# First full version of the ViT tower: patch embedding, gated scan attention and a top-2 mixture of experts with hand-placed SBUF and hand-written semaphores

A Trainium2 kernel in raw Bass, reviewed for correctness before it was run.

## The reference

~~~python
import numpy as np
import jax
import jax.numpy as jnp
def _softmax(x, axis=-1):
    return jax.nn.softmax(x, axis=axis)
def _gelu(x):
    return jax.nn.gelu(x, approximate=True)
def _silu(x):
    return jax.nn.silu(x)
def _sigmoid(x):
    return jax.nn.sigmoid(x)
def _layernorm(x, axis=-1, eps=1e-05):
    m = jnp.mean(x, axis=axis, keepdims=True)
    v = jnp.var(x, axis=axis, keepdims=True)
    return (x - m) / jnp.sqrt(v + eps)
def _scatter_add(tgt, idx, src, axis=0):
    return tgt.at[idx].add(src)
def _segment_sum(src, seg, n):
    return jax.ops.segment_sum(src, seg, n)
kernel_name = 'mk_vit_tower_d1_tok_img1024_r4_a7ff59'
def setup_inputs(seed: int=0):
    np.random.seed(seed)
    _w = jnp.asarray
    def _rec_inputs():
        import jax
        import jax.numpy as jnp
        _rk = jax.random.key(seed)
        x = -0.000222058 + 0.999998 * jax.random.normal(jax.random.fold_in(_rk, 1), (64, 3, 64, 64), jnp.float32)
        return x
    x = _rec_inputs()
    def _L0_tok_setup():
        import jax, jax.numpy as jnp
        import numpy as np
        P = 16
        C = 3
        D = 256
        def _patchify(x, p):
            B, Cc, H, W = x.shape
            gh, gw = (H // p, W // p)
            x = x.reshape(B, Cc, gh, p, gw, p)
            x = x.transpose(0, 2, 4, 1, 3, 5)
            return x.reshape(B, gh * gw, Cc * p * p)
        key = jax.random.key(seed)
        k1, k2, k3, k4, k5 = jax.random.split(key, 5)
        patch_dim = C * P * P
        s1 = 1.0 / np.sqrt(patch_dim)
        s2 = 1.0 / np.sqrt(D)
        return {'x': jax.random.normal(k1, (32, C, 128, 128), dtype=jnp.float32), 'W1': jax.random.uniform(k2, (patch_dim, D), jnp.float32, -s1, s1), 'b1': jax.random.uniform(k3, (D,), jnp.float32, -s1, s1), 'W2': jax.random.uniform(k4, (D, D), jnp.float32, -s2, s2), 'b2': jax.random.uniform(k5, (D,), jnp.float32, -s2, s2)}
    _L0_tok_all = _L0_tok_setup()
    _L0_tok_in = {k: v for k, v in _L0_tok_all.items() if k in ('W1', 'b1', 'W2', 'b2')}
    del _L0_tok_all
    def _L0_attn_setup():
        import jax, jax.numpy as jnp
        import numpy as np
        import math
        B_SZ, L, D, S = (4, 1024, 256, 64)
        def _blelloch_exclusive_scan(a, b):
            def combine(p, q):
                pa, pb = p
                qa, qb = q
                return (pa * qa, pa * qb + pb)
            _, b_inc = jax.lax.associative_scan(combine, (a, b), axis=1)
            return jnp.concatenate([jnp.zeros_like(b_inc[:, :1]), b_inc[:, :-1]], axis=1)
        key = jax.random.key(seed)
        k0, k1, k2, k3 = jax.random.split(key, 4)
        x = jax.random.normal(k0, (B_SZ, L, D), dtype=jnp.float32)
        B_w = jax.random.normal(k1, (S, D), dtype=jnp.float32) * (1.0 / math.sqrt(D))
        C_w = jax.random.normal(k2, (D, S), dtype=jnp.float32) * (1.0 / math.sqrt(S))
        gate_w = jax.random.normal(k3, (D, D), dtype=jnp.float32) * (1.0 / math.sqrt(D))
        gate_b = jnp.zeros((D,), dtype=jnp.float32)
        log_decay = jnp.full((D,), math.log(0.9), dtype=jnp.float32)
        return {'x': x, 'B_w': B_w, 'C_w': C_w, 'gate_w': gate_w, 'gate_b': gate_b, 'log_decay': log_decay}
    _L0_attn_all = _L0_attn_setup()
    _L0_attn_in = {k: v for k, v in _L0_attn_all.items() if k in ('B_w', 'C_w', 'gate_w', 'gate_b', 'log_decay')}
    del _L0_attn_all
    def _L0_ffn_setup():
        import jax, jax.numpy as jnp
        import numpy as np
        key = jax.random.key(seed)
        ks = jax.random.split(key, 6)
        B, L, D, E = (4, 512, 256, 4)
        H = 4 * D
        x = jax.random.normal(ks[0], (B, L, D), dtype=jnp.float32)
        rW1 = jax.random.normal(ks[1], (D, 2 * D), dtype=jnp.float32) * (2.0 / D) ** 0.5
        rb1 = jnp.zeros((2 * D,), dtype=jnp.float32)
        rW2 = jax.random.normal(ks[2], (2 * D, E), dtype=jnp.float32) * (2.0 / (2 * D)) ** 0.5
        rb2 = jnp.zeros((E,), dtype=jnp.float32)
        We1 = jax.random.normal(ks[3], (E, D, H), dtype=jnp.float32) * (2.0 / D) ** 0.5
        be1 = jnp.zeros((E, H), dtype=jnp.float32)
        We2 = jax.random.normal(ks[4], (E, H, D), dtype=jnp.float32) * (2.0 / H) ** 0.5
        be2 = jnp.zeros((E, D), dtype=jnp.float32)
        return {'x': x, 'rW1': rW1, 'rb1': rb1, 'rW2': rW2, 'rb2': rb2, 'We1': We1, 'be1': be1, 'We2': We2, 'be2': be2}
    _L0_ffn_all = _L0_ffn_setup()
    _L0_ffn_in = {k: v for k, v in _L0_ffn_all.items() if k in ('rW1', 'rb1', 'rW2', 'rb2', 'We1', 'be1', 'We2', 'be2')}
    del _L0_ffn_all
    return {'x': x, 'L0_tok_W1': _L0_tok_in['W1'], 'L0_tok_b1': _L0_tok_in['b1'], 'L0_tok_W2': _L0_tok_in['W2'], 'L0_tok_b2': _L0_tok_in['b2'], 'L0_attn_B_w': _L0_attn_in['B_w'], 'L0_attn_C_w': _L0_attn_in['C_w'], 'L0_attn_gate_w': _L0_attn_in['gate_w'], 'L0_attn_gate_b': _L0_attn_in['gate_b'], 'L0_attn_log_decay': _L0_attn_in['log_decay'], 'L0_ffn_rW1': _L0_ffn_in['rW1'], 'L0_ffn_rb1': _L0_ffn_in['rb1'], 'L0_ffn_rW2': _L0_ffn_in['rW2'], 'L0_ffn_rb2': _L0_ffn_in['rb2'], 'L0_ffn_We1': _L0_ffn_in['We1'], 'L0_ffn_be1': _L0_ffn_in['be1'], 'L0_ffn_We2': _L0_ffn_in['We2'], 'L0_ffn_be2': _L0_ffn_in['be2']}
def reference(x, L0_tok_W1, L0_tok_b1, L0_tok_W2, L0_tok_b2, L0_attn_B_w, L0_attn_C_w, L0_attn_gate_w, L0_attn_gate_b, L0_attn_log_decay, L0_ffn_rW1, L0_ffn_rb1, L0_ffn_rW2, L0_ffn_rb2, L0_ffn_We1, L0_ffn_be1, L0_ffn_We2, L0_ffn_be2):
    import jax
    import jax.numpy as jnp
    def _L0_tok_ref(x, W1, b1, W2, b2):
        import jax, jax.numpy as jnp
        import numpy as np
        P = 16
        C = 3
        D = 256
        def _patchify(x, p):
            B, Cc, H, W = x.shape
            gh, gw = (H // p, W // p)
            x = x.reshape(B, Cc, gh, p, gw, p)
            x = x.transpose(0, 2, 4, 1, 3, 5)
            return x.reshape(B, gh * gw, Cc * p * p)
        patches = _patchify(x, P)
        h = jax.nn.silu(jnp.einsum('blk,kd->bld', patches, W1) + b1)
        return jnp.einsum('bld,de->ble', h, W2) + b2
    def _L0_attn_ref(x, B_w, C_w, gate_w, gate_b, log_decay):
        import jax, jax.numpy as jnp
        import numpy as np
        import math
        B_SZ, L, D, S = (4, 1024, 256, 64)
        def _blelloch_exclusive_scan(a, b):
            def combine(p, q):
                pa, pb = p
                qa, qb = q
                return (pa * qa, pa * qb + pb)
            _, b_inc = jax.lax.associative_scan(combine, (a, b), axis=1)
            return jnp.concatenate([jnp.zeros_like(b_inc[:, :1]), b_inc[:, :-1]], axis=1)
        Bu = jnp.einsum('bld,sd->bls', x, B_w)
        Bu_proj = jnp.einsum('bls,ds->bld', Bu, C_w)
        decay = jax.nn.sigmoid(log_decay)
        a = jnp.broadcast_to(decay, Bu_proj.shape)
        h = _blelloch_exclusive_scan(a, Bu_proj)
        gate = jax.nn.sigmoid(jnp.einsum('bld,ed->ble', x, gate_w) + gate_b)
        return gate * h
    def _L0_ffn_ref(x, rW1, rb1, rW2, rb2, We1, be1, We2, be2):
        import jax, jax.numpy as jnp
        import numpy as np
        E = We1.shape[0]
        top_k = min(2, E)
        rh = jax.nn.gelu(x @ rW1 + rb1, approximate=False)
        router_logits = rh @ rW2 + rb2
        router_probs = jax.nn.softmax(router_logits, axis=-1)
        expert_weights, expert_indices = jax.lax.top_k(router_probs, top_k)
        one_hot = jax.nn.one_hot(expert_indices, E, dtype=x.dtype)
        token_mask = one_hot.sum(axis=2)
        combine_w = (one_hot * expert_weights[..., None]).sum(axis=2)
        out = jnp.zeros_like(x)
        for e in range(E):
            xi = x * token_mask[..., e:e + 1]
            h = jax.nn.gelu(xi @ We1[e] + be1[e], approximate=False)
            yo = h @ We2[e] + be2[e]
            out = out + yo * combine_w[..., e:e + 1]
        return out
    h = _L0_tok_ref(x, L0_tok_W1, L0_tok_b1, L0_tok_W2, L0_tok_b2)
    h = h + _L0_attn_ref(_layernorm(h, axis=-1), L0_attn_B_w, L0_attn_C_w, L0_attn_gate_w, L0_attn_gate_b, L0_attn_log_decay)
    h = h + _L0_ffn_ref(_layernorm(h, axis=-1), L0_ffn_rW1, L0_ffn_rb1, L0_ffn_rW2, L0_ffn_rb2, L0_ffn_We1, L0_ffn_be1, L0_ffn_We2, L0_ffn_be2)
    return h
_drawn_inputs = setup_inputs
def setup_inputs(seed=0):
    import zlib
    import numpy as np
    out = dict(_drawn_inputs(seed))
    spreads = {'L0_attn_gate_b': (0.0, 0.1),
     'L0_attn_log_decay': (-0.10536051541566849, 0.2),
     'L0_ffn_rb1': (0.0, 0.1),
     'L0_ffn_rb2': (0.0, 0.1),
     'L0_ffn_be1': (0.0, 0.1),
     'L0_ffn_be2': (0.0, 0.1)}
    factors = {}
    for name, (base, spread) in spreads.items():
        noise = np.random.default_rng([zlib.crc32(name.encode()), seed]).standard_normal(out[name].shape)
        drawn = base * np.exp(spread * noise) if base else spread * noise
        out[name] = jnp.asarray(drawn.astype(out[name].dtype))
    for name, factor in factors.items():
        out[name] = (out[name] * factor).astype(out[name].dtype)
    return out
~~~

## The kernel

A first version; none has passed the check yet.

The kernel runs the whole tower on one core, with every SBUF buffer at a fixed offset and every cross-engine order written as a semaphore. Large matmuls use float32r hi/lo splits in three passes to keep near-fp32 accuracy at float32r speed. The router's top-2 choice is turned into at most 19 single-expert tiles of 128 slots. A software-pipelined loop gathers rows, applies the expert MLP and scatter-adds weighted results onto the residual already stored in `out`.

~~~python
import concourse.bass as bass
from concourse import mybir
TOKENS, D, KP, S, R, E, HID = 1024, 256, 768, 64, 512, 4, 1024
SEQ = 16
P = 128
G = TOKENS // P
HT = TOKENS // 2
DC, KC, RC, HC = D // P, KP // P, R // P, HID // P
TOPK = 2
NT = (TOPK * TOKENS + E * (P - 1)) // P
NTP = NT + 1
EPS = 1e-5
C_IDENT, C_IOTA, C_TRI, C_ONES = 0, 128, 256, 384
C_THR19 = 512
C_IOTA20 = C_THR19 + NT
C_THR8 = C_IOTA20 + NTP
C_TOK1 = C_THR8 + G
C_PAD = C_TOK1 + G
C_TRI4 = C_PAD + 1
C_RESET = C_TRI4 + E * E
C_NEGHALF = C_RESET + E * G
C_COLS = C_NEGHALF + G
V_B1, V_GB, V_LD, V_RB1, V_RW2 = 0, DC, 2 * DC, 3 * DC, 3 * DC + RC
V_COLS = V_RW2 + RC * E
def tower(nc, xT, w1, w2, b2, bw, cw, gw, rw1, rb2, we1, be1, we2, be2, vecs, consts, out):
    f32, f32r, i32 = mybir.dt.float32, mybir.dt.float32r, mybir.dt.int32
    ALU = mybir.AluOpType
    ACT = mybir.ActivationFunctionType
    AX = mybir.AxisListType
    BASE = 16512
    KB = 1024
    def place(name, shape, at, dt=f32):
        return nc.alloc_sbuf_tensor_at(name, [P] + shape, dt, offset=BASE + int(at * KB))
    w1e_hi = place("w1e_hi", [E, DC, HID], 0, f32r)
    w1e_raw = place("w1e_raw", [E, DC, HID], 32)
    w1e_lo = place("w1e_lo", [E, DC, HID], 32, f32r)
    w2e_hi = place("w2e_hi", [E, HC, D], 64, f32r)
    w2e_raw = place("w2e_raw", [E, HC, D], 96)
    w2e_lo = place("w2e_lo", [E, HC, D], 96, f32r)
    x_hi = place("x_hi", [KC, TOKENS], 64, f32r)
    w1_hi = place("w1_hi", [KC, D], 88, f32r)
    x_raw = place("x_raw", [KC, TOKENS], 96)
    x_lo = place("x_lo", [KC, TOKENS], 96, f32r)
    w1_raw = place("w1_raw", [KC, D], 120)
    w1_lo = place("w1_lo", [KC, D], 120, f32r)
    scan_out = place("scan_out", [DC, TOKENS], 64)
    bu_hi = place("bu_hi", [TOKENS], 80, f32r)
    bu_lo = place("bu_lo", [TOKENS], 84, f32r)
    gate = place("gate", [DC, TOKENS], 88)
    rh = place("rh", [RC, TOKENS], 64)
    be1_bc = place("be1_bc", [E, HID], 128)
    be2_bc = place("be2_bc", [E, D], 144)
    b2_bc = place("b2_bc", [D], 148)
    cst = place("cst", [C_COLS], 149)
    vec = place("vec", [V_COLS], 151.75)
    rb2_bc = place("rb2_bc", [E], 151.875)
    decay = place("decay", [DC], 151.90625)
    stats = place("stats", [G, 6], 151.9375)
    mv = place("mv", [G, 2], 152.125)
    veps = place("veps", [G], 152.1875)
    rstd = place("rstd", [G], 152.21875)
    e_of_tile = place("e_of_tile", [NTP], 152.25, i32)
    gather_idx = place("gather_idx", [NTP], 152.34375, i32)
    scatter_idx = place("scatter_idx", [NTP], 152.4375, i32)
    slot_w = place("slot_w", [NTP], 152.53125)
    rw1_hi = place("rw1_hi", [DC, R], 152.75, f32r)
    rw1_raw = place("rw1_raw", [DC, R], 156.75)
    rw1_lo = place("rw1_lo", [DC, R], 156.75, f32r)
    gw_hi = place("gw_hi", [DC, D], 160.75, f32r)
    gw_raw = place("gw_raw", [DC, D], 162.75)
    gw_lo = place("gw_lo", [DC, D], 162.75, f32r)
    w2_hi = place("w2_hi", [DC, D], 164.75, f32r)
    w2_raw = place("w2_raw", [DC, D], 166.75)
    w2_lo = place("w2_lo", [DC, D], 166.75, f32r)
    cw_hi = place("cw_hi", [D], 168.75, f32r)
    cw_raw = place("cw_raw", [D], 169.75)
    cw_lo = place("cw_lo", [D], 169.75, f32r)
    bw_st = place("bw_st", [DC, 2 * S], 170.75, f32r)
    bw_raw = place("bw_raw", [DC, S], 206.75)
    h = place("h", [G, D], 171.75)
    xn = place("xn", [G, D], 179.75)
    h1_hi = place("h1_hi", [DC, TOKENS], 187.75, f32r)
    h1_raw = place("h1_raw", [DC, TOKENS], 195.75)
    h1_lo = place("h1_lo", [DC, TOKENS], 195.75, f32r)
    xT_hi = place("xT_hi", [DC, TOKENS], 187.75, f32r)
    xT_lo = place("xT_lo", [DC, TOKENS], 195.75, f32r)
    scan_a = place("scan_a", [DC, HT], 64 + 8)
    zero = place("zero", [D], 205.75)
    RT = 152.75
    lg = place("lg", [G, E], RT)
    lmax = place("lmax", [G], RT + .125)
    lsum = place("lsum", [G], RT + .15625)
    lrec = place("lrec", [G], RT + .1875)
    ex = place("ex", [G, E], RT + .25)
    pr = place("pr", [G, E], RT + .375)
    beats = place("beats", [G, E, E], RT + .5)
    ties = place("ties", [G, E, E], RT + 1)
    rank = place("rank", [G, E], RT + 1.5)
    mask = place("mask", [E, G], RT + 1.625)
    incl = place("incl", [E, G], RT + 1.75)
    full = place("full", [E, G], RT + 1.875)
    ntile = place("ntile", [E], RT + 2)
    tincl = place("tincl", [E], RT + 2.03125)
    tstart = place("tstart", [E], RT + 2.0625)
    reach = place("reach", [NTP, E - 1], RT + 2.125)
    e_f = place("e_f", [NTP], RT + 2.375)
    pos = place("pos", [E, G], RT + 2.5)
    selpos = place("selpos", [E, G], RT + 2.625)
    isb = place("isb", [E, G], RT + 2.75)
    isa = place("isa", [E, G], RT + 2.875)
    psum2 = place("psum2", [G], RT + 3)
    pos2 = place("pos2", [2, G], RT + 3.0625)
    slot2 = place("slot2", [2, G], RT + 3.125)
    w2s = place("w2s", [2, G], RT + 3.1875)
    hi2 = place("hi2", [2 * G], RT + 3.25)
    lo2 = place("lo2", [2 * G], RT + 3.3125)
    vals = place("vals", [2 * G, 3], RT + 3.375)
    wtmp = place("wtmp", [E, G], RT + 3.5625)
    thr_ge = place("thr_ge", [2 * G, NT], RT + 3.75)
    oh_hi = place("oh_hi", [2 * G, NTP], RT + 5)
    tab_rhs = place("tab_rhs", [2 * G, 3, NTP], RT + 6.25, f32r)
    oh_lo = place("oh_lo", [2 * G, P], RT + 10, f32r)
    tab = place("tab", [3, NTP], RT + 18)
    padz = place("padz", [NTP], RT + 18.25)
    y = place("y", [2, D], 171.75)
    y_w = place("y_w", [2, D], 173.75)
    xg_hi = place("xg_hi", [2, DC, P], 175.75, f32r)
    xg_lo = place("xg_lo", [2, DC, P], 177.75, f32r)
    hpre = place("hpre", [2, HID], 179.75)
    hT_hi = place("hT_hi", [2, HC, P], 187.75, f32r)
    hT_raw = place("hT_raw", [2, HC, P], 195.75)
    hT_lo = place("hT_lo", [2, HC, P], 195.75, f32r)
    xg = place("xg", [2, D], 203.75)
    xn_rows = nc.dram_tensor("xn_rows", [TOKENS, D], f32, kind="Internal").ap()
    bank = [nc.alloc_psum_tensor(f"bank{i}", [P, 512], f32) for i in range(8)]
    def sem(name):
        return nc.alloc_semaphore(name)
    x_in = [sem(f"x_in{k}") for k in range(KC)]
    small_in, mid_in, be_in = sem("small_in"), sem("mid_in"), sem("be_in")
    w1e_in = [sem(f"w1e_in{e}") for e in range(E)]
    w2e_in = [sem(f"w2e_in{e}") for e in range(E)]
    x_hi_ok, x_ok = sem("x_hi_ok"), sem("x_ok")
    wsm_hi_ok, wsm_ok = sem("wsm_hi_ok"), sem("wsm_ok")
    w1e_hi_ok, w1e_ok = sem("w1e_hi_ok"), sem("w1e_ok")
    w2e_hi_ok, w2e_ok = sem("w2e_hi_ok"), sem("w2e_ok")
    embed_done, silu_done, h1_ok = sem("embed_done"), sem("silu_done"), sem("h1_ok")
    tok_done, h_ok = sem("tok_done"), sem("h_ok")
    veps_ok, rstd_ok, xn_ok = sem("veps_ok"), sem("rstd_ok"), sem("xn_ok")
    xnT_done, xT_hi_ok, xT_ok = sem("xnT_done"), sem("xT_hi_ok"), sem("xT_ok")
    bu_done, bu_hi_ok, bu_ok = sem("bu_done"), sem("bu_hi_ok"), sem("bu_ok")
    gate_done, gate_ok, decay_ok = sem("gate_done"), sem("gate_ok"), sem("decay_ok")
    c_done, attn_ok, attnT_done, h2_ok = sem("c_done"), sem("attn_ok"), sem("attnT_done"), sem("h2_ok")
    router_done, rh_ok, logits_done = sem("router_done"), sem("rh_ok"), sem("logits_done")
    shifted_ok, exp_ok, mask_ok, counts_done = sem("shifted_ok"), sem("exp_ok"), sem("mask_ok"), sem("counts_done")
    onehot_ok, table_done, emap_ok, idx_ok = sem("onehot_ok"), sem("table_done"), sem("emap_ok"), sem("idx_ok")
    xn_stored, h2_stored, zero_ok = sem("xn_stored"), sem("h2_stored"), sem("zero_ok")
    gathered = [sem("gathered0"), sem("gathered1")]
    xgT_done, xg_hi_ok, xg_ok = sem("xgT_done"), sem("xg_hi_ok"), sem("xg_ok")
    up_done, hpre_ok, hT_done = sem("up_done"), sem("hpre_ok"), sem("hT_done")
    gelu_ok, hT_ok, down_done = sem("gelu_ok"), sem("hT_ok"), sem("down_done")
    y_ok, yw_ok, scattered = sem("y_ok"), sem("yw_ok"), sem("scattered")
    dve_step = sem("dve_step")
    ident = cst[:, C_IDENT:C_IDENT + P]
    def half(k):
        return slice(k * HT, (k + 1) * HT)
    def rows(g):
        return slice(g * P, (g + 1) * P)
    def bf(ap):
        return ap.bitcast(f32)
    FULL = range(4, 18)
    with nc.Block() as block:
        @block.sync
        def _(sp):
            for k in range(KC):
                sp.dma_start(x_raw[:, k, :], xT[k, :, :]).then_inc(x_in[k], 16)
                sp.dma_start(w1_raw[:, k, :], w1[k * P:(k + 1) * P, :]).then_inc(x_in[k], 16)
            for e in range(E):
                sp.dma_start(w1e_raw[:, e], we1[e].rearrange("(c p) n -> p c n", p=P)).then_inc(w1e_in[e], 16)
            sp.dma_start(be1_bc[:, :, :], be1.partition_broadcast(P)).then_inc(be_in, 16)
            sp.dma_start(be2_bc[:, :, :], be2.partition_broadcast(P)).then_inc(be_in, 16)
            sp.wait_ge(embed_done, 2 * DC)
            for e in range(E):
                sp.dma_start(w2e_raw[:, e], we2[e].rearrange("(c p) n -> p c n", p=P)).then_inc(w2e_in[e], 16)
            sp.wait_ge(zero_ok, 1)
            sp.dma_start(out[TOKENS:TOKENS + P, :], zero[:, :]).then_inc(h2_stored, 16)
            for k in range(2):
                gs = slice(4 * k, 4 * k + 4)
                sp.wait_ge(h2_ok, 4 * (k + 1))
                sp.dma_start(out[half(k), :].rearrange("(g p) n -> p g n", p=P), h[:, gs, :]).then_inc(h2_stored, 16)
                sp.wait_ge(xn_ok, G + 4 * (k + 1))
                sp.dma_start(xn_rows[half(k), :].rearrange("(g p) n -> p g n", p=P), xn[:, gs, :]).then_inc(xn_stored, 16)
        @block.gpsimd
        def _(pool):
            pool.dma_start(vec[:, :], vecs[:, :]).then_inc(small_in, 16)
            pool.dma_start(cst[:, :], consts[:, :]).then_inc(small_in, 16)
            pool.dma_start(b2_bc[:, :], b2.partition_broadcast(P)).then_inc(small_in, 16)
            pool.dma_start(rb2_bc[:, :], rb2.partition_broadcast(P)).then_inc(small_in, 16)
            pool.dma_start(w2_raw[:, :, :], w2.rearrange("(c p) n -> p c n", p=P)).then_inc(small_in, 16)
            pool.dma_start(bw_raw[:, :, :], bw.rearrange("(c p) n -> p c n", p=P)).then_inc(mid_in, 16)
            pool.dma_start(cw_raw[0:S, :], cw[:, :]).then_inc(mid_in, 16)
            pool.dma_start(cw_raw[S:2 * S, :], cw[:, :]).then_inc(mid_in, 16)
            pool.dma_start(gw_raw[:, :, :], gw.rearrange("(c p) n -> p c n", p=P)).then_inc(mid_in, 16)
            pool.dma_start(rw1_raw[:, :, :], rw1.rearrange("(c p) n -> p c n", p=P)).then_inc(mid_in, 16)
            nc.gpsimd.memset(zero[:, :], 0.0).then_inc(zero_ok, 1)
            def inverse_deviation(n):
                k = n % 2
                pool.wait_ge(veps_ok, n + 1)
                nc.gpsimd.tensor_tensor(rstd[:, 4 * k:4 * k + 4], veps[:, 4 * k:4 * k + 4],
                                        cst[:, C_NEGHALF:C_NEGHALF + 4], ALU.pow).then_inc(rstd_ok, 1)
            def low_part(e):
                pool.wait_ge(w1e_hi_ok, e + 1)
                nc.gpsimd.tensor_tensor(w1e_lo[:, e], w1e_raw[:, e], bf(w1e_hi[:, e]), ALU.subtract).then_inc(w1e_ok, 1)
            pool.wait_ge(small_in, 80)
            inverse_deviation(0)
            inverse_deviation(1)
            low_part(0)
            low_part(1)
            inverse_deviation(2)
            inverse_deviation(3)
            low_part(2)
            low_part(3)
            pool.wait_ge(idx_ok, 1)
            pool.wait_ge(xn_stored, 32)
            def gather(j):
                if j >= NT:
                    return
                if j >= 2:
                    pool.wait_ge(gathered[j % 2], 16 * (j // 2))
                    pool.wait_ge(xgT_done, j - 1)
                nc.gpsimd.indirect_dma_start(
                    out=xg[:, j % 2, :], out_offset=None, in_=xn_rows[:, :],
                    in_offset=bass.IndirectOffsetOnAxis(ap=gather_idx[:, j:j + 1], axis=0),
                ).then_inc(gathered[j % 2], 16)
            for j in range(5):
                gather(j)
            pool.wait_ge(h2_stored, 48)
            for j in range(NT):
                gather(j + 5)
                if j >= 1:
                    pool.wait_ge(scattered, 16 * j)
                pool.wait_ge(yw_ok, j + 1)
                nc.gpsimd.indirect_dma_start(
                    out=out[:, :], out_offset=bass.IndirectOffsetOnAxis(ap=scatter_idx[:, j:j + 1], axis=0),
                    in_=y_w[:, j % 2, :], in_offset=None, compute_op=ALU.add,
                ).then_inc(scattered, 16)
            pool.wait_ge(scattered, 16 * NT)
        @block.scalar
        def _(act):
            def hi_part(dst, src, done):
                nc.scalar.activation(dst, src, ACT.Copy).then_inc(done, 1)
            for k in range(KC):
                act.wait_ge(x_in[k], 32)
                nc.scalar.activation(w1_hi[:, k, :], w1_raw[:, k, :], ACT.Copy)
                hi_part(x_hi[:, k, :], x_raw[:, k, :], x_hi_ok)
            act.wait_ge(small_in, 80)
            hi_part(w2_hi[:, :, :], w2_raw[:, :, :], wsm_hi_ok)
            act.wait_ge(mid_in, 80)
            hi_part(bw_st[:, :, 0:S], bw_raw[:, :, :], wsm_hi_ok)
            hi_part(gw_hi[:, :, :], gw_raw[:, :, :], wsm_hi_ok)
            hi_part(cw_hi[:, :], cw_raw[:, :], wsm_hi_ok)
            hi_part(rw1_hi[:, :, :], rw1_raw[:, :, :], wsm_hi_ok)
            for k in range(2):
                for oc in range(DC):
                    act.wait_ge(embed_done, k * DC + oc + 1)
                    b = bank[k * DC + oc]
                    nc.scalar.activation(h1_raw[:, oc, half(k)], b[:, :], ACT.Silu, bias=vec[:, V_B1 + oc:V_B1 + oc + 1])
                    nc.scalar.activation(h1_hi[:, oc, half(k)], b[:, :], ACT.Silu,
                                         bias=vec[:, V_B1 + oc:V_B1 + oc + 1]).then_inc(silu_done, 1)
            nc.scalar.activation(decay[:, :], vec[:, V_LD:V_LD + DC], ACT.Sigmoid).then_inc(decay_ok, 1)
            def w1e_high(e):
                act.wait_ge(w1e_in[e], 16)
                hi_part(w1e_hi[:, e], w1e_raw[:, e], w1e_hi_ok)
            w1e_high(0)
            w1e_high(1)
            for k in range(2):
                for c in range(DC):
                    act.wait_ge(xnT_done, k * DC + c + 1)
                    hi_part(xT_hi[:, c, half(k)], bank[k * DC + c][:, :], xT_hi_ok)
            for k in range(2):
                act.wait_ge(bu_done, k + 1)
                hi_part(bu_hi[:, half(k)], bank[4 + k][:, :], bu_hi_ok)
                for oc in range(DC):
                    act.wait_ge(gate_done, k * DC + oc + 1)
                    nc.scalar.activation(gate[:, oc, half(k)], bank[6 + oc][:, :], ACT.Sigmoid,
                                         bias=vec[:, V_GB + oc:V_GB + oc + 1]).then_inc(gate_ok, 1)
            w1e_high(2)
            w1e_high(3)
            for k in range(2):
                for c in range(DC):
                    act.wait_ge(xnT_done, 4 + k * DC + c + 1)
                    hi_part(xT_hi[:, c, half(k)], bank[k * DC + c][:, :], xT_hi_ok)
            act.wait_ge(attnT_done, G)
            for n in range(2 * RC):
                k, rc = divmod(n, RC)
                act.wait_ge(router_done, n + 1)
                nc.scalar.activation(rh[:, rc, half(k)], bank[4 + n % 4][:, :], ACT.Gelu,
                                     bias=vec[:, V_RB1 + rc:V_RB1 + rc + 1]).then_inc(rh_ok, 1)
            act.wait_ge(shifted_ok, 1)
            nc.scalar.activation(ex[:, :, :], lg[:, :, :], ACT.Exp).then_inc(exp_ok, 1)
            act.wait_ge(logits_done, 2)
            for e in range(E):
                act.wait_ge(w2e_in[e], 16)
                hi_part(w2e_hi[:, e], w2e_raw[:, e], w2e_hi_ok)
            def xg_high(j, par):
                act.wait_ge(xgT_done, j + 1)
                hi_part(xg_hi[:, par], bank[3][:, 0:D].rearrange("p (c t) -> p c t", c=DC), xg_hi_ok)
            def gelu(j, par, first):
                for n in range(2):
                    act.wait_ge(hT_done, 2 * j + n + 1)
                    if not first and n == 0:
                        act.wait_ge(down_done, j - 1)
                    src = bank[6 + n][:, :].rearrange("p (c t) -> p c t", t=P)
                    nc.scalar.activation(hT_raw[:, par, 4 * n:4 * n + 4], src, ACT.Gelu)
                    nc.scalar.activation(hT_hi[:, par, 4 * n:4 * n + 4], src, ACT.Gelu).then_inc(gelu_ok, 1)
            def weigh(j, par, first):
                act.wait_ge(y_ok, j + 1)
                if not first:
                    act.wait_ge(scattered, 16 * (j - 1))
                nc.scalar.activation(y_w[:, par, :], y[:, par, :], ACT.Copy,
                                     scale=slot_w[:, bass.ds(j, 1)]).then_inc(yw_ok, 1)
            def step(i, par, lo=True):
                if lo or i + 1 < NT:
                    xg_high(i + 1, 1 - par)
                gelu(i - 1, 1 - par, False)
                weigh(i - 2, par, False)
            xg_high(0, 0)
            xg_high(1, 1)
            xg_high(2, 0)
            gelu(0, 0, True)
            xg_high(3, 1)
            gelu(1, 1, True)
            weigh(0, 0, True)
            xg_high(4, 0)
            gelu(2, 0, False)
            weigh(1, 1, True)
            with act.Fori(FULL.start, FULL.stop, 2) as i:
                step(i, 0)
                step(i + 1, 1)
            for i in range(FULL.stop, NT + 2):
                if i - 1 < NT:
                    gelu(i - 1, (i - 1) % 2, False)
                weigh(i - 2, i % 2, False)
        @block.vector
        def _(dve):
            steps = [0]
            V = nc.vector
            def then(ins):
                steps[0] += 1
                ins.then_inc(dve_step, 1)
                dve.wait_ge(dve_step, steps[0])
            def lo_part(dst, src, hi, done):
                V.tensor_tensor(dst, src, bf(hi), ALU.subtract).then_inc(done, 1)
            for k in range(KC):
                dve.wait_ge(x_hi_ok, k + 1)
                V.tensor_tensor(w1_lo[:, k, :], w1_raw[:, k, :], bf(w1_hi[:, k, :]), ALU.subtract)
                lo_part(x_lo[:, k, :], x_raw[:, k, :], x_hi[:, k, :], x_ok)
            dve.wait_ge(wsm_hi_ok, 1)
            lo_part(w2_lo[:, :, :], w2_raw[:, :, :], w2_hi[:, :, :], wsm_ok)
            for k in range(2):
                for oc in range(DC):
                    dve.wait_ge(silu_done, k * DC + oc + 1)
                    lo_part(h1_lo[:, oc, half(k)], h1_raw[:, oc, half(k)], h1_hi[:, oc, half(k)], h1_ok)
            dve.wait_ge(wsm_hi_ok, 5)
            lo_part(bw_st[:, :, S:2 * S], bw_raw[:, :, :], bw_st[:, :, 0:S], wsm_ok)
            lo_part(gw_lo[:, :, :], gw_raw[:, :, :], gw_hi[:, :, :], wsm_ok)
            lo_part(cw_lo[:, :], cw_raw[:, :], cw_hi[:, :], wsm_ok)
            def normalise(n):
                k = n % 2
                gs = range(4 * k, 4 * k + 4)
                for g in gs:
                    last = V.bn_stats(stats[:, g, :], h[:, g, :])
                then(last)
                for g in gs:
                    last = V.bn_aggr(mv[:, g, :], stats[:, g, :])
                then(last)
                V.tensor_scalar(veps[:, 4 * k:4 * k + 4], mv[:, 4 * k:4 * k + 4, 1], EPS, None,
                                ALU.add).then_inc(veps_ok, 1)
                dve.wait_ge(rstd_ok, n + 1)
                for g in gs:
                    V.tensor_scalar(xn[:, g, :], h[:, g, :], mv[:, g, 0:1], rstd[:, g:g + 1], ALU.subtract,
                                    ALU.mult).then_inc(xn_ok, 1)
            def xT_low(n):
                k = n % 2
                for c in range(DC):
                    dve.wait_ge(xT_hi_ok, n * DC + c + 1)
                    lo_part(xT_lo[:, c, half(k)], bank[k * DC + c][:, :], xT_hi[:, c, half(k)], xT_ok)
            for k in range(2):
                for g in range(4 * k, 4 * k + 4):
                    dve.wait_ge(tok_done, g + 1)
                    ins = V.tensor_tensor(h[:, g, :], bank[4 + g % 4][:, 0:D], b2_bc[:, :], ALU.add)
                    ins.then_inc(h_ok, 1)
                dve.wait_ge(h_ok, 4 * (k + 1))
                normalise(k)
            for k in range(2):
                xT_low(k)
            then(V.memset(scan_a[:, :, :], 1.0))
            then(V.memset(scan_a[:, :, :].rearrange("p c (b t) -> p c b t", t=SEQ)[:, :, :, 0:1], 0.0))
            dve.wait_ge(decay_ok, 1)
            for c in range(DC):
                last = V.tensor_scalar(scan_a[:, c, :], scan_a[:, c, :], decay[:, c:c + 1], None, ALU.mult)
            then(last)
            for k in range(2):
                dve.wait_ge(bu_hi_ok, k + 1)
                lo_part(bu_lo[:, half(k)], bank[4 + k][:, :], bu_hi[:, half(k)], bu_ok)
                for oc in range(DC):
                    n = k * DC + oc
                    dve.wait_ge(c_done, n + 1)
                    then(V.tensor_tensor_scan(scan_out[:, oc, half(k)], scan_a[:, oc, :], bank[n][:, :], 0.0,
                                              ALU.mult, ALU.add))
                    dve.wait_ge(gate_ok, n + 1)
                    gv = gate[:, oc, half(k)].rearrange("p (b t) -> p b t", t=SEQ)
                    sv = scan_out[:, oc, half(k)].rearrange("p (b t) -> p b t", t=SEQ)
                    V.tensor_tensor(gv[:, :, 1:SEQ], gv[:, :, 1:SEQ], sv[:, :, 0:SEQ - 1], ALU.mult)
                    V.memset(gv[:, :, 0:1], 0.0).then_inc(attn_ok, 1)
            lo_part(rw1_lo[:, :, :], rw1_raw[:, :, :], rw1_hi[:, :, :], wsm_ok)
            for k in range(2):
                for g in range(4 * k, 4 * k + 4):
                    dve.wait_ge(attnT_done, g + 1)
                    V.tensor_tensor(h[:, g, :], bank[4 + g % 4][:, 0:D], h[:, g, :], ALU.add).then_inc(h2_ok, 1)
                dve.wait_ge(h2_ok, 4 * (k + 1))
                normalise(2 + k)
            for k in range(2):
                xT_low(2 + k)
            def up(ap, n):
                return ap.unsqueeze(2).broadcast_to([P, ap.shape[1], n])
            def lead(ap, n):
                return ap.unsqueeze(1).broadcast_to([P, n, ap.shape[1]])
            def ge(ap):
                return ap.rearrange("p e g -> p g e")
            dve.wait_ge(logits_done, 2)
            then(V.tensor_tensor(lg[:, :, :], bank[0][:, 0:G * E].rearrange("p (g e) -> p g e", e=E),
                                 lead(rb2_bc[:, :], G), ALU.add))
            then(V.tensor_reduce(lmax[:, :], lg[:, :, :], AX.X, ALU.max))
            V.tensor_tensor(lg[:, :, :], lg[:, :, :], up(lmax[:, :], E), ALU.subtract).then_inc(shifted_ok, 1)
            dve.wait_ge(exp_ok, 1)
            then(V.tensor_reduce(lsum[:, :], ex[:, :, :], AX.X, ALU.add))
            then(V.reciprocal(lrec[:, :], lsum[:, :]))
            then(V.tensor_tensor(pr[:, :, :], ex[:, :, :], up(lrec[:, :], E), ALU.mult))
            pj = pr[:, :, :].unsqueeze(2).broadcast_to([P, G, E, E])
            pe_ = pr[:, :, :].unsqueeze(3).broadcast_to([P, G, E, E])
            V.tensor_tensor(beats[:, :, :, :], pj, pe_, ALU.is_gt)
            then(V.tensor_tensor(ties[:, :, :, :], pj, pe_, ALU.is_equal))
            t4 = ties[:, :, :, :].rearrange("p g e j -> p g (e j)")
            b4 = beats[:, :, :, :].rearrange("p g e j -> p g (e j)")
            then(V.tensor_tensor(t4, t4, lead(cst[:, C_TRI4:C_TRI4 + E * E], G), ALU.mult))
            then(V.tensor_tensor(b4, b4, t4, ALU.add))
            then(V.tensor_reduce(rank[:, :, :], beats[:, :, :, :], AX.X, ALU.add))
            V.tensor_scalar(ge(mask[:, :, :]), rank[:, :, :], TOPK - 0.5, None, ALU.is_lt).then_inc(mask_ok, 1)
            dve.wait_ge(counts_done, 1)
            below = bank[1][:, 0:E * G].rearrange("p (e g) -> p e g", g=G)
            whole = bank[1][:, E * G:2 * E * G]
            flat = lambda t: t[:, :, :].rearrange("p e g -> p (e g)")
            then(V.tensor_tensor_scan(flat(incl), cst[:, C_RESET:C_RESET + E * G], whole, 0.0, ALU.mult, ALU.add))
            then(V.tensor_tensor(full[:, :, :], incl[:, :, G - 1:G].broadcast_to([P, E, G]),
                                 lead(cst[:, C_THR8:C_THR8 + G], E), ALU.is_gt))
            then(V.tensor_reduce(ntile[:, :], full[:, :, :], AX.X, ALU.add))
            then(V.tensor_tensor_scan(tincl[:, :], cst[:, C_ONES:C_ONES + E], ntile[:, :], 0.0, ALU.mult, ALU.add))
            then(V.tensor_tensor(tstart[:, :], tincl[:, :], ntile[:, :], ALU.subtract))
            then(V.tensor_tensor(reach[:, :, :], up(cst[:, C_IOTA20:C_IOTA20 + NTP], E - 1),
                                 lead(tstart[:, 1:E], NTP), ALU.is_ge))
            then(V.tensor_reduce(e_f[:, :], reach[:, :, :], AX.X, ALU.add))
            V.tensor_copy(e_of_tile[:, :], e_f[:, :]).then_inc(emap_ok, 1)
            then(V.tensor_tensor(flat(incl), flat(incl), whole, ALU.subtract))
            then(V.tensor_tensor(incl[:, :, :], incl[:, :, :], below, ALU.add))
            then(V.scalar_tensor_tensor(pos[:, :, :], up(tstart[:, :], G), float(P), incl[:, :, :], ALU.mult, ALU.add))
            then(V.scalar_tensor_tensor(selpos[:, :, :], pos[:, :, :], 1.0, mask[:, :, :], ALU.add, ALU.mult))
            V.tensor_reduce(pos2[:, 1, :], ge(selpos[:, :, :]), AX.X, ALU.max)
            then(V.tensor_reduce(psum2[:, :], ge(selpos[:, :, :]), AX.X, ALU.add))
            V.tensor_tensor(pos2[:, 0, :], psum2[:, :], pos2[:, 1, :], ALU.subtract)
            then(V.tensor_tensor(isb[:, :, :], selpos[:, :, :], lead(pos2[:, 1, :], E), ALU.is_equal))
            then(V.tensor_tensor(isa[:, :, :], mask[:, :, :], isb[:, :, :], ALU.subtract))
            then(V.tensor_tensor(isb[:, :, :], isb[:, :, :], pr[:, :, :].rearrange("p g e -> p e g"), ALU.mult))
            then(V.tensor_tensor(isa[:, :, :], isa[:, :, :], pr[:, :, :].rearrange("p g e -> p e g"), ALU.mult))
            V.tensor_reduce(w2s[:, 0, :], ge(isa[:, :, :]), AX.X, ALU.add)
            then(V.tensor_reduce(w2s[:, 1, :], ge(isb[:, :, :]), AX.X, ALU.add))
            w2f = w2s[:, :, :].rearrange("p a g -> p (a g)")
            p2f = pos2[:, :, :].rearrange("p a g -> p (a g)")
            s2f = slot2[:, :, :].rearrange("p a g -> p (a g)")
            then(V.tensor_scalar(s2f, p2f, -1.0, None, ALU.add))
            then(V.tensor_tensor(thr_ge[:, :, :], up(s2f, NT), lead(cst[:, C_THR19:C_THR19 + NT], 2 * G), ALU.is_ge))
            then(V.tensor_reduce(hi2[:, :], thr_ge[:, :, :], AX.X, ALU.add))
            V.scalar_tensor_tensor(lo2[:, :], hi2[:, :], -float(P), s2f, ALU.mult, ALU.add)
            then(V.tensor_tensor(oh_hi[:, :, :], up(hi2[:, :], NTP), lead(cst[:, C_IOTA20:C_IOTA20 + NTP], 2 * G),
                                 ALU.is_equal))
            for a in range(2):
                V.tensor_copy(vals[:, a * G:(a + 1) * G, 0], cst[:, C_TOK1:C_TOK1 + G])
            then(V.tensor_copy(vals[:, :, 1].bitcast(f32r), w2f))
            then(V.tensor_tensor(vals[:, :, 2], w2f, vals[:, :, 1], ALU.subtract))
            V.tensor_tensor(tab_rhs[:, :, :, :], oh_hi[:, :, :].unsqueeze(2).broadcast_to([P, 2 * G, 3, NTP]),
                            vals[:, :, :].unsqueeze(3).broadcast_to([P, 2 * G, 3, NTP]), ALU.mult)
            V.tensor_tensor(oh_lo[:, :, :], lead(cst[:, C_IOTA:C_IOTA + P], 2 * G), up(lo2[:, :], P),
                            ALU.is_equal).then_inc(onehot_ok, 1)
            dve.wait_ge(table_done, 1)
            then(V.tensor_copy(tab[:, :, :], bank[2][:, 0:3 * NTP].rearrange("p (k j) -> p k j", k=3)))
            V.tensor_tensor(slot_w[:, :], tab[:, 1, :], tab[:, 2, :], ALU.add)
            V.tensor_scalar(gather_idx[:, :], tab[:, 0, :], -1.0, 0.0, ALU.add, ALU.max)
            then(V.tensor_scalar(padz[:, :], tab[:, 0, :], 0.0, cst[:, C_PAD:C_PAD + 1], ALU.is_equal, ALU.mult))
            V.scalar_tensor_tensor(scatter_idx[:, :], tab[:, 0, :], -1.0, padz[:, :], ALU.add,
                                   ALU.add).then_inc(idx_ok, 1)
            for e in range(E):
                dve.wait_ge(w2e_hi_ok, e + 1)
                lo_part(w2e_lo[:, e], w2e_raw[:, e], w2e_hi[:, e], w2e_ok)
            dve.wait_ge(be_in, 32)
            dve.wait_ge(emap_ok, 1)
            def evacuate(i, par, first):
                e = dve.value_load(e_of_tile[0:1, bass.ds(i, 1)], min_val=0, max_val=E - 1)
                for n in range(2):
                    dve.wait_ge(up_done, 2 * i + n + 1)
                    if not first:
                        dve.wait_ge(hT_done, 2 * i - 3 + n)
                    V.tensor_tensor(hpre[:, par, n * 512:(n + 1) * 512], bank[4 + n][:, :],
                                    be1_bc[:, bass.ds(e, 1), n * 512:(n + 1) * 512].squeeze(1), ALU.add).then_inc(hpre_ok, 1)
            def xg_low(j, par):
                dve.wait_ge(xg_hi_ok, j + 1)
                lo_part(xg_lo[:, par], bank[3][:, 0:D].rearrange("p (c t) -> p c t", c=DC), xg_hi[:, par], xg_ok)
            def split(j, par):
                for n in range(2):
                    dve.wait_ge(gelu_ok, 2 * j + n + 1)
                    s = slice(4 * n, 4 * n + 4)
                    lo_part(hT_lo[:, par, s], hT_raw[:, par, s], hT_hi[:, par, s], hT_ok)
            def result(j, par, first):
                e = dve.value_load(e_of_tile[0:1, bass.ds(j, 1)], min_val=0, max_val=E - 1)
                dve.wait_ge(down_done, j + 1)
                if not first:
                    dve.wait_ge(yw_ok, j - 1)
                V.tensor_tensor(y[:, par, :], bank[par][:, 0:D],
                                be2_bc[:, bass.ds(e, 1), :].squeeze(1), ALU.add).then_inc(y_ok, 1)
            def step(i, par):
                evacuate(i, par, False)
                xg_low(i + 1, 1 - par)
                split(i - 1, 1 - par)
                result(i - 2, par, False)
            xg_low(0, 0)
            for i in range(4):
                evacuate(i, i % 2, i < 2)
                xg_low(i + 1, (i + 1) % 2)
                if i >= 1:
                    split(i - 1, (i - 1) % 2)
                if i >= 2:
                    result(i - 2, i % 2, i - 2 < 2)
            with dve.Fori(FULL.start, FULL.stop, 2) as i:
                step(i, 0)
                step(i + 1, 1)
            for i in range(FULL.stop, NT + 2):
                if i < NT:
                    evacuate(i, i % 2, False)
                if i - 1 < NT:
                    split(i - 1, (i - 1) % 2)
                result(i - 2, i % 2, False)
        @block.tensor
        def _(pe):
            T = nc.tensor
            def three(dst, st_hi, st_lo, mv_hi, mv_lo, first, last):
                T.matmul(dst, st_hi, mv_hi, start=first, stop=False)
                T.matmul(dst, st_hi, mv_lo, start=False, stop=False)
                return T.matmul(dst, st_lo, mv_hi, start=False, stop=last)
            for k in range(KC):
                pe.wait_ge(x_ok, k + 1)
                for hf in range(2):
                    for oc in range(DC):
                        o = slice(oc * P, (oc + 1) * P)
                        ins = three(bank[hf * DC + oc][:, :], w1_hi[:, k, o], w1_lo[:, k, o],
                                    x_hi[:, k, half(hf)], x_lo[:, k, half(hf)], k == 0, k == KC - 1)
                        if k == KC - 1:
                            ins.then_inc(embed_done, 1)
            pe.wait_ge(wsm_ok, 1)
            for g in range(G):
                pe.wait_ge(h1_ok, DC * (g // 4 + 1))
                if g >= 4:
                    pe.wait_ge(h_ok, g - 3)
                for c in range(DC):
                    ins = three(bank[4 + g % 4][:, 0:D], h1_hi[:, c, rows(g)], h1_lo[:, c, rows(g)],
                                w2_hi[:, c, :], w2_lo[:, c, :], c == 0, c == DC - 1)
                ins.then_inc(tok_done, 1)
            def transpose_xn(n):
                k = n % 2
                for c in range(DC):
                    for g in range(4 * k, 4 * k + 4):
                        pe.wait_ge(xn_ok, (n // 2) * G + g + 1)
                        ins = T.transpose(bank[k * DC + c][:, rows(g % 4)], xn[:, g, c * P:(c + 1) * P], ident)
                    ins.then_inc(xnT_done, 1)
            transpose_xn(0)
            transpose_xn(1)
            pe.wait_ge(wsm_ok, 4)
            for k in range(2):
                pe.wait_ge(xT_ok, DC * (k + 1))
                pe.wait_ge(h_ok, G)
                dst = bank[4 + k][:, :]
                for c in range(DC):
                    T.matmul(dst, bw_st[:, c, :], xT_hi[:, c, half(k)], start=c == 0, stop=False)
                    ins = T.matmul(dst, bw_st[:, c, :], xT_lo[:, c, half(k)], start=False, stop=c == DC - 1)
                ins.then_inc(bu_done, 1)
                for oc in range(DC):
                    o = slice(oc * P, (oc + 1) * P)
                    if k == 1:
                        pe.wait_ge(gate_ok, oc + 1)
                    for c in range(DC):
                        ins = three(bank[6 + oc][:, :], gw_hi[:, c, o], gw_lo[:, c, o],
                                    xT_hi[:, c, half(k)], xT_lo[:, c, half(k)], c == 0, c == DC - 1)
                    ins.then_inc(gate_done, 1)
                pe.wait_ge(bu_ok, k + 1)
                for oc in range(DC):
                    o = slice(oc * P, (oc + 1) * P)
                    three(bank[k * DC + oc][:, :], cw_hi[:, o], cw_lo[:, o], bu_hi[:, half(k)], bu_lo[:, half(k)],
                          True, True).then_inc(c_done, 1)
            pe.wait_ge(gate_ok, 2 * DC)
            for g in range(G):
                pe.wait_ge(attn_ok, DC * (g // 4 + 1))
                if g >= 4:
                    pe.wait_ge(h2_ok, g - 3)
                for c in range(DC):
                    ins = T.transpose(bank[4 + g % 4][:, c * P:(c + 1) * P], gate[:, c, rows(g)], ident)
                ins.then_inc(attnT_done, 1)
            transpose_xn(2)
            transpose_xn(3)
            pe.wait_ge(wsm_ok, 5)
            for n in range(2 * RC):
                k, rc = divmod(n, RC)
                pe.wait_ge(xT_ok, 2 * DC + DC * (k + 1))
                pe.wait_ge(h2_ok, G)
                if n >= 4:
                    pe.wait_ge(rh_ok, n - 3)
                o = slice(rc * P, (rc + 1) * P)
                for c in range(DC):
                    ins = three(bank[4 + n % 4][:, :], rw1_hi[:, c, o], rw1_lo[:, c, o],
                                xT_hi[:, c, half(k)], xT_lo[:, c, half(k)], c == 0, c == DC - 1)
                ins.then_inc(router_done, 1)
            for g in range(G):
                pe.wait_ge(rh_ok, RC * (g // 4 + 1))
                for rc in range(RC):
                    ins = T.matmul(bank[0][:, g * E:(g + 1) * E], rh[:, rc, rows(g)],
                                   vec[:, V_RW2 + rc * E:V_RW2 + (rc + 1) * E], start=rc == 0, stop=rc == RC - 1)
                if g % 4 == 3:
                    ins.then_inc(logits_done, 1)
            pe.wait_ge(mask_ok, 1)
            mflat = mask[:, :, :].rearrange("p e g -> p (e g)")
            T.matmul(bank[1][:, 0:E * G], cst[:, C_TRI:C_TRI + P], mflat, start=True, stop=True)
            T.matmul(bank[1][:, E * G:2 * E * G], cst[:, C_ONES:C_ONES + P], mflat, start=True,
                     stop=True).then_inc(counts_done, 1)
            pe.wait_ge(onehot_ok, 1)
            for a in range(2 * G):
                ins = T.matmul(bank[2][:, 0:3 * NTP], oh_lo[:, a, :],
                               tab_rhs[:, a].rearrange("p k j -> p (k j)"), start=a == 0, stop=a == 2 * G - 1)
            ins.then_inc(table_done, 1)
            def turn_in(j, par, count):
                pe.wait_ge(gathered[par], 16 * count)
                if not isinstance(j, int) or j >= 1:
                    pe.wait_ge(xg_ok, j)
                for c in range(DC):
                    ins = T.transpose(bank[3][:, c * P:(c + 1) * P], xg[:, par, c * P:(c + 1) * P], ident)
                ins.then_inc(xgT_done, 1)
            def up_proj(i, par, first):
                e = pe.value_load(e_of_tile[0:1, bass.ds(i, 1)], min_val=0, max_val=E - 1)
                pe.wait_ge(xg_ok, i + 1)
                for n in range(2):
                    if not first:
                        pe.wait_ge(hpre_ok, 2 * i - 1 + n)
                    hs = slice(n * 512, (n + 1) * 512)
                    for c in range(DC):
                        w_hi = w1e_hi[:, bass.ds(e, 1), c, hs].squeeze(1)
                        w_lo = w1e_lo[:, bass.ds(e, 1), c, hs].squeeze(1)
                        ins = three(bank[4 + n][:, :], xg_hi[:, par, c, :], xg_lo[:, par, c, :], w_hi, w_lo,
                                    c == 0, c == DC - 1)
                    ins.then_inc(up_done, 1)
            def turn(j, par, first):
                for n in range(2):
                    pe.wait_ge(hpre_ok, 2 * j + n + 1)
                    if not first:
                        pe.wait_ge(gelu_ok, 2 * j - 1 + n)
                    for c in range(4):
                        hc = 4 * n + c
                        ins = T.transpose(bank[6 + n][:, rows(c)], hpre[:, par, hc * P:(hc + 1) * P], ident)
                    ins.then_inc(hT_done, 1)
            def down_proj(j, par, first):
                e = pe.value_load(e_of_tile[0:1, bass.ds(j, 1)], min_val=0, max_val=E - 1)
                if not first:
                    pe.wait_ge(y_ok, j - 1)
                for hc in range(HC):
                    if hc % 4 == 0:
                        pe.wait_ge(hT_ok, 2 * j + hc // 4 + 1)
                    w_hi = w2e_hi[:, bass.ds(e, 1), hc, :].squeeze(1)
                    w_lo = w2e_lo[:, bass.ds(e, 1), hc, :].squeeze(1)
                    ins = three(bank[par][:, 0:D], hT_hi[:, par, hc, :], hT_lo[:, par, hc, :], w_hi, w_lo,
                                hc == 0, hc == HC - 1)
                ins.then_inc(down_done, 1)
            pe.wait_ge(emap_ok, 1)
            turn_in(0, 0, 1)
            pe.wait_ge(w1e_ok, E)
            for i in range(4):
                up_proj(i, i % 2, i == 0)
                turn_in(i + 1, (i + 1) % 2, (i + 1) // 2 + 1)
                if i >= 1:
                    turn(i - 1, (i - 1) % 2, i - 1 == 0)
                if i == 2:
                    pe.wait_ge(w2e_ok, E)
                if i >= 2:
                    down_proj(i - 2, i % 2, i - 2 < 2)
            with pe.Fori(FULL.start // 2, FULL.stop // 2) as m:
                for par in range(2):
                    i = 2 * m + par
                    up_proj(i, par, False)
                    turn_in(i + 1, 1 - par, m + 1 + par)
                    turn(i - 1, 1 - par, False)
                    down_proj(i - 2, par, False)
            for i in range(FULL.stop, NT + 2):
                if i < NT:
                    up_proj(i, i % 2, False)
                if i - 1 < NT:
                    turn(i - 1, (i - 1) % 2, False)
                down_proj(i - 2, i % 2, False)
def kernel(**inputs):
    import numpy as np
    import concourse.bacc as bacc
    from concourse import mybir as mb
    from concourse.bass_utils import run_bass_kernel_spmd
    a = {k.replace("L0_", ""): np.asarray(v) for k, v in inputs.items()}
    gh = 4
    xT = a["x"].reshape(64, 3, gh, 16, gh, 16).transpose(1, 3, 5, 0, 2, 4).reshape(KC, P, TOKENS)
    def cols(v):
        return v.reshape(-1, P).T
    vecs = np.concatenate([cols(a["tok_b1"]), cols(a["attn_gate_b"]), cols(a["attn_log_decay"]), cols(a["ffn_rb1"]),
                           a["ffn_rW2"].reshape(RC, P, E).transpose(1, 0, 2).reshape(P, RC * E)], axis=1)
    p = np.arange(P)
    one = np.ones((P, 1))
    consts = np.concatenate([
        np.eye(P), one * p, p[:, None] < p[None, :], np.ones((P, P)), one * (P * np.arange(1, NT + 1)),
        one * np.arange(NTP), one * (P * np.arange(G)), p[:, None] + P * np.arange(G) + 1, p[:, None] + TOKENS + 1,
        one * (np.arange(E)[None, :] < np.arange(E)[:, None]).reshape(1, -1),
        one * (np.arange(E * G) % G != 0), np.full((P, G), -0.5)], axis=1).astype(np.float32)
    arrays = {
        "xT": xT, "w1": a["tok_W1"], "w2": a["tok_W2"], "b2": a["tok_b2"], "bw": a["attn_B_w"].T, "cw": a["attn_C_w"].T,
        "gw": a["attn_gate_w"].T, "rw1": a["ffn_rW1"], "rb2": a["ffn_rb2"], "we1": a["ffn_We1"], "be1": a["ffn_be1"],
        "we2": a["ffn_We2"], "be2": a["ffn_be2"], "vecs": vecs, "consts": consts,
    }
    arrays = {k: np.ascontiguousarray(v) for k, v in arrays.items()}
    nc = bacc.Bacc("TRN2", target_bir_lowering=False, num_devices=1)
    aps = {k: nc.dram_tensor(f"in_{k}", v.shape, mb.dt.from_np(v.dtype), kind="ExternalInput").ap()
           for k, v in arrays.items()}
    out = nc.dram_tensor("out_rows", (TOKENS + P, D), mb.dt.float32, kind="ExternalOutput").ap()
    tower(nc, *(aps[k] for k in arrays), out)
    r = run_bass_kernel_spmd(nc, [{f"in_{k}": v for k, v in arrays.items()}], core_ids=[0])
    return r.results[0]["out_rows"][:TOKENS].reshape(64, SEQ, D)
~~~

## The check

The check is the build for the chip, then a run in the instruction-level simulator with its race detector on. The run must end, and the outputs must be finite and agree with the reference within bounds. The ways it can end:

A. it passes
B. a data race: two accesses to the same memory (SBUF, PSUM or DRAM) that nothing orders, a PSUM bank conflict among them
C. a semaphore race: a wait that different increments can meet, or an increment or clear that is not ordered with a wait and can change what the wait sees
D. deadlock or hang: instructions wait on each other for ever, whether the build finds the cycle, the simulator stops, or the run times out
E. NaN or inf turns up in an output or on the way
F. wrong values: finite, but they differ from the reference by more than the check allows
G. a read of memory that was never written or still holds another tile's data, or an access out of bounds
H. the build refuses the kernel: no space, an operand or instruction that the hardware rules do not allow, or a check of the builder such as low-precision accumulation
I. the chip stops the program with an error

## The review, before the run

**SBUF reuse in the expert phase (least trusted).** `h` is at 171.75–179.75 KB. Four expert buffers lie on it: `y` 171.75, `y_w` 173.75, `xg_hi` 175.75 and `xg_lo` 177.75.

SP stores `h` with `sp.dma_start(out[half(k), :]..., h[:, gs, :]).then_inc(h2_stored, 16)`. The k=1 store reads 175.75–179.75 KB, exactly `xg_hi` and `xg_lo`. The k=0 store reads exactly `y` and `y_w`.

Only one instruction waits on that semaphore: `pool.wait_ge(h2_stored, 48)`. It comes after `for j in range(5): gather(j)`. Gather 0 waits only for `idx_ok` and `xn_stored` ≥ 32.

The first overwrite follows this chain: gather 0, `gathered[0]`, `turn_in(0)`, `xgT_done`, then ACT's `xg_high(0)`, which writes `xg_hi[:, 0]` over `h[:, 4, :]`. No link carries `h2_stored`. DVE's `xg_low(0)` and `result(0)` and ACT's `weigh(0)` have the same gap.

The `xn` store is issued after the `h` store on the same queue. That does not help: the Trainium skill's "DMA: Bandwidth & Descriptors" says completion is not FIFO per issuing engine, and only the full semaphore count proves a transfer done. The time gap is long in practice, but nothing orders the read against the write.

The other overlays are ordered:
- `hpre` over `xn`: covered by `xn_stored` 32 through the gather.
- `w2e_raw` over `x_raw`/`w1_raw`: `embed_done` 4.
- `w2e_hi` over `rh`, `gate` and `bu_*`: `logits_done` 2.
- Router scratch from 152.75 to 171.1 KB over the small weights: `logits_done` 2.
- `hT_*` over `xT_*`: PE is past the router.

**Numerics: the scan.** The reference's combine returns `pa * qb + pb` with p the earlier element. The inclusive result is Σ dⁱ·b_i, weighted by absolute position. The kernel's `tensor_tensor_scan(..., scan_a, bank, 0.0, mult, add)` computes state = d·state + b, which is Σ d^(t−i)·b_i.

After the shift, token 2 should be b0 + d·b1 but comes out as d·b0 + b1. With d near 0.47 and b of order one, this is a large error that also changes routing. A run that reached the comparison would give wrong values.

**Counts and loops.** NT=19 and the loop covers i=4..17. `xg_high`, `xg_low` and `turn_in` cover 0..18. `gelu`, `split` and `turn` cover 0..18, and so do `weigh`, `result` and `down_proj`. The gather count `m + 1 + par` equals j//2+1 for both parities. Reuse waits such as `hT_done ≥ 2i−3+n`, `gelu_ok ≥ 2j−1+n`, `down_done ≥ j−1` and `scattered ≥ 16(j−1)` each name the right predecessor. The prologue traced across the engines shows no cycle.

**Semaphores.** Shared DMA semaphores are waited on only at full totals (32, 48, 80). The gather and scatter semaphores have one transfer in flight each.

**PSUM.** Bank 3 goes PE, ACT, DVE, then back through `xg_ok`. Banks 4/5, 6/7 and 0/1 return through `hpre_ok`, `gelu_ok` and `y_ok`. The logits groups in bank 0 are finished one after another, so each `start` is harmless. No VectorE instruction has two PSUM inputs.

**Same-engine DVE dependencies.** Dependent steps use `then`, or a wait on `h_ok` or `h2_ok`. The unwaited ones have a later waited instruction before their consumer.

**Indices and init.** The tile bound holds: floor(2556/128)=19. Padding slots gather row 0 with weight 0 and scatter to distinct rows 1024+p. `bw_st` and `cw_raw` are fully written. SBUF ends near 223.4 KB, under 224.

**Build risks.** These are register-valued waits, GpSimd `pow`, and float32r operands produced through aliases. All look deliberate, and none contradicts a rule shown.

Chances: A 1, B 56, C 3, D 3, E 1, F 25, G 2, H 8, I 1.
Forecast: B.

## The result

The version gave wrong values.

~~~text
output 0 (64, 16, 256): relative error 1.109e+00 (under 2e-2 is asked for); farthest at (54, 7, 45): 5.798771858215332 for -2.8848764896392822
~~~

## The repair

A later version passed the same check. Against the failing version:

~~~diff
--- before.py
+++ after.py
@@ -84,7 +84,8 @@
     h1_lo = place("h1_lo", [DC, TOKENS], 195.75, f32r)
     xT_hi = place("xT_hi", [DC, TOKENS], 187.75, f32r)
     xT_lo = place("xT_lo", [DC, TOKENS], 195.75, f32r)
-    scan_a = place("scan_a", [DC, HT], 64 + 8)
+    carry = place("carry", [HT], 64 + 8)
+    powers = place("powers", [DC, SEQ], 64 + 10)
     zero = place("zero", [D], 205.75)
     RT = 152.75
     lg = place("lg", [G, E], RT)
@@ -393,11 +394,13 @@
                 normalise(k)
             for k in range(2):
                 xT_low(k)
-            then(V.memset(scan_a[:, :, :], 1.0))
-            then(V.memset(scan_a[:, :, :].rearrange("p c (b t) -> p c b t", t=SEQ)[:, :, :, 0:1], 0.0))
+            then(V.memset(carry[:, :], 1.0))
+            V.memset(carry[:, :].rearrange("p (b t) -> p b t", t=SEQ)[:, :, 0:1], 0.0)
+            then(V.memset(powers[:, :, :], 1.0))
             dve.wait_ge(decay_ok, 1)
             for c in range(DC):
-                last = V.tensor_scalar(scan_a[:, c, :], scan_a[:, c, :], decay[:, c:c + 1], None, ALU.mult)
+                last = V.tensor_tensor_scan(powers[:, c, 1:SEQ], decay[:, c:c + 1].broadcast_to([P, SEQ - 1]),
+                                            carry[:, 0:1].broadcast_to([P, SEQ - 1]), 1.0, ALU.mult, ALU.add)
             then(last)
             for k in range(2):
                 dve.wait_ge(bu_hi_ok, k + 1)
@@ -405,11 +408,13 @@
                 for oc in range(DC):
                     n = k * DC + oc
                     dve.wait_ge(c_done, n + 1)
-                    then(V.tensor_tensor_scan(scan_out[:, oc, half(k)], scan_a[:, oc, :], bank[n][:, :], 0.0,
+                    gv = gate[:, oc, half(k)].rearrange("p (b t) -> p b t", t=SEQ)
+                    sv = scan_out[:, oc, half(k)].rearrange("p (b t) -> p b t", t=SEQ)
+                    then(V.tensor_tensor(sv, bank[n][:, :].rearrange("p (b t) -> p b t", t=SEQ),
+                                         powers[:, oc, :].unsqueeze(1).broadcast_to([P, HT // SEQ, SEQ]), ALU.mult))
+                    then(V.tensor_tensor_scan(scan_out[:, oc, half(k)], carry[:, :], scan_out[:, oc, half(k)], 0.0,
                                               ALU.mult, ALU.add))
                     dve.wait_ge(gate_ok, n + 1)
-                    gv = gate[:, oc, half(k)].rearrange("p (b t) -> p b t", t=SEQ)
-                    sv = scan_out[:, oc, half(k)].rearrange("p (b t) -> p b t", t=SEQ)
                     V.tensor_tensor(gv[:, :, 1:SEQ], gv[:, :, 1:SEQ], sv[:, :, 0:SEQ - 1], ALU.mult)
                     V.memset(gv[:, :, 0:1], 0.0).then_inc(attn_ok, 1)
             lo_part(rw1_lo[:, :, :], rw1_raw[:, :, :], rw1_hi[:, :, :], wsm_ok)
~~~

## Why

The fault is the recurrence run by the attention scan. The reference combines an earlier element p with a later element q as `return (pa * qa, pa * qb + pb)`. The decay multiplies the later value, and the earlier value is carried unchanged. With one decay d per channel, the inclusive result at position t is the sum over i ≤ t of dⁱ·b_i. Each term is weighted by its absolute position in the sequence.

The failing kernel fills `scan_a` with the decay, with 0 at the first token of each 16. It then issues `V.tensor_tensor_scan(scan_out[:, oc, half(k)], scan_a[:, oc, :], bank[n][:, :], 0.0,` with `ALU.mult, ALU.add`. That computes state = d·state + b, the sum of d^(t−i)·b_i. Here the oldest term is weakest, whereas in the reference the newest is.

Both sides then shift by one: the kernel multiplies `gv[:, :, 1:SEQ]` by `sv[:, :, 0:SEQ - 1]` and zeroes token 0. The outputs compare as follows:

- token 0: 0 in both;
- token 1: b0 in both;
- token 2: b0 + d·b1 wanted, d·b0 + b1 computed;
- token 3: b0 + d·b1 + d²·b2 wanted, d²·b0 + d·b1 + b2 computed.

`log_decay` is near −0.105, so d is near 0.474. At token 7, where the report finds its farthest element (54, 7, 45), b0 should weigh 1 and weighs about d⁶ = 0.011. b6 should weigh 0.011 and weighs 1.

So 14 of every 16 tokens get a wrong attention term. That term is added into `h`, normalised again, and fed to the router and the experts. The values stay finite, so the only report is the comparison: `relative error 1.109e+00 (under 2e-2 is asked for)`.

The repair replaces `scan_a` with two tables:

- `carry` is 1 everywhere and 0 at each sequence start.
- `powers` has `powers[0]` = 1 from the memset. The rest is a scan with initial state 1.0, multiplier `decay` and addend `carry[:, 0:1]`, which is 0. It therefore holds d, d², up to d¹⁵.

A `tensor_tensor` multiplies each b_t by d^t into `scan_out`. A scan with `carry` as multiplier then forms a plain running sum that resets every 16 tokens. That is the reference's sum exactly, so this is a cure and not a silenced check. No cross-engine wait, bound or comparison was changed; on DVE the `then` steps moved with the new instructions, and one was added before the running sum.

Within the diff, moving the `gv` and `sv` definitions up only makes `sv` available earlier. The two `place` lines reuse the 4 KB that `scan_a` held at 72 KB: `carry` takes 2 KB and `powers` 128 bytes at 74 KB.

The store of `h` and the overlay of `xg_hi`, `xg_lo`, `y` and `y_w` on it are untouched by the diff, and the later version passed with them. They are not the cause.

No run shows how the 1.109 divides between the attention term itself and the routing changes that follow from it.

## On a chip

A chip should give wrong values too, because the instruction sequence computes a different formula from the reference, and a wrong formula does not by itself raise an error. This rests on the kernel's code and the reference; no chip run is shown.

## The review in hindsight

The review named the cause and worked it out: "token 2 should be b0 + d·b1 but comes out as d·b0 + b1". It still forecast B at 56 and gave F only 25.

That no link carries `h2_stored` is true. The step that went wrong is "That does not help", said of the `xn` store issued later on the same queue and backed by completion not being FIFO per issuing engine. The Trainium skill's "DMA: Bandwidth & Descriptors" illustrates that with a later transfer on one engine behind an earlier one on sixteen. The review did not count engines here. Both the `h` store and the `xn` store run over 128 partitions, so each uses all 16, on the same SP queue.

The same page says that within one queue of one engine, an earlier descriptor has finished reading once a later one completes. The hazard on `h` is an overwrite after a read. The `xn` store of each half is issued after that half's `h` store, so `pool.wait_ge(xn_stored, 32)` before the first gather already implies both reads of `h` are over.

The failing run reached the value comparison, and the later version passed with those lines unchanged. The scan was a certain error by plain arithmetic and should have outranked an ordering question left half checked.

## What to carry to other kernels

When a kernel replaces a reference's associative scan with a hardware recurrence, expand both for the first three or four positions. Read which operand the decay multiplies in the reference's own combine, and do not assume the usual form; positions 0 and 1 can agree by accident.

Before calling an overwrite unordered behind a DMA, work out which engines each transfer uses and whether a later transfer on the same queue, covering those engines, is waited for at its full count. Finished reads and finished writes follow different rules.
